# A change to a kernel

A Trainium2 kernel in raw Bass. Each change is traced through the code before it is run; then its result is given, and at the end why.

## The inputs

From the reference program:

~~~python
kernel_name = 'mk_decoder_postln_d2_seqx_r4_847a3f'
~~~

The reference program's inputs, by name, type and shape:

~~~text
x: float32 [16, 128, 512]
ctx_512: float32 [16, 128, 128]
L0_attn_wq: float32 [512, 512]
L0_attn_bq: float32 [512]
L0_attn_wk: float32 [128, 512]
L0_attn_bk: float32 [128]
L0_attn_wv: float32 [128, 512]
L0_attn_bv: float32 [128]
L0_attn_wo: float32 [512, 512]
L0_attn_bo: float32 [512]
L0_xattn_Wq: float32 [2048, 512]
L0_xattn_w_kc_q: float32 [16, 128, 384]
L0_xattn_w_kc_kv: float32 [16, 128, 128]
L0_xattn_W_qr: float32 [16, 384, 64]
L0_xattn_W_kr: float32 [16, 128, 64]
L0_xattn_Wo: float32 [512, 2048]
L0_ffn_w1: float32 [1408, 512]
L0_ffn_w2: float32 [1408, 512]
L0_ffn_w3: float32 [512, 1408]
L1_attn_Wqkv: float32 [512, 1536]
L1_attn_bqkv: float32 [1536]
L1_attn_Wout: float32 [512, 512]
L1_attn_bout: float32 [512]
L1_attn_slopes: float32 [16]
L1_xattn_Wq: float32 [512, 512]
L1_xattn_Wkv_expand: float32 [1024, 128]
L1_xattn_Wout: float32 [512, 512]
L1_ffn_gate_weight: float32 [8, 512]
L1_ffn_gate_up_weights: float32 [8, 704, 512]
L1_ffn_down_weights: float32 [8, 512, 352]
L1_ffn_shared_gate_up: float32 [1408, 512]
L1_ffn_shared_down: float32 [512, 704]
~~~

## The kernel

This version passes the check below. Parts that the changes do not touch are left out, as marked.

~~~python
import concourse.bass as bass
from concourse import mybir
from contextlib import ExitStack
F32 = mybir.dt.float32
F32R = mybir.dt.float32r
U32 = mybir.dt.uint32
ALU = mybir.AluOpType
ACT = mybir.ActivationFunctionType
AX = mybir.AxisListType.X
P = 128
B = 16
DM = 512
C = DM // P
GT = 4
G = B // GT
N = GT * P
H = 16
D = DM // H
# ... lines 19 to 41 left out
        self.S, self.xth, self.xtl, self.bank_of = S, xth, xtl, bank_of
        self.full, self.hi, self.lo = sem("xt_full"), sem("xt_hi"), sem("xt_lo")
    def on_pe(self, pe, t):
        S = self.S
# ... lines 46 to 82 left out
class Late:
    def __init__(self, S, sb, sem, rows):
        self.S, self.rows = S, rows
# ... lines 86 to 95 left out
    def on_dve_normalize(self, dve):
        for k, (st, row) in enumerate(zip(self.st, self.rows)):
            dve.wait_ge(self.rs, k + 1)
            x = self.S.X[:, row, :]
            dve.tensor_scalar(x, x, st.mv[:, 0:1], st.rs[:, 0:1], ALU.subtract, ALU.mult).then_inc(self.normed, 1)
# ... lines 101 to 115 left out
class Phase:
# ... lines 117 to 120 left out
    def sb(self, name, shape, dt=F32):
        return self.ctx.enter_context(self.nc.sbuf_tensor(f"{self.name}_{name}", shape, dt))
# ... lines 123 to 159 left out
def attention_phase(nc, S, kind, w):
# ... lines 161 to 163 left out
    soft = kind != "decay"
    bias = kind != "causal"
    scale = D ** -0.5
    NPP = 2 if soft else 4
    with Phase(nc, kind) as phase:
# ... lines 169 to 184 left out
        pt = sb("pt", [P, 2, H, P])
# ... lines 186 to 189 left out
        if soft:
            pr = sb("pr", [P, 2, 8, P])
            nb = sb("nb", [P, 2, 8])
            sums, rec = sb("sums", [P, 2, H]), sb("rec", [P, 2, H])
            spread = sb("spread", [P, DM])
            rts, on = sb("rts", [P, DM]), sb("on", [P, 2, DM])
            maskr, identr = sb("maskr", [P, P], F32R), sb("identr", [P, P], F32R)
# ... lines 197 to 201 left out
        if bias:
# ... lines 203 to 210 left out
        if kind == "decay":
            dec = sb("dec", [P, H, P])
# ... lines 213 to 219 left out
        else:
            ws = [pr[:, :, :, :].rearrange("p s h n -> p (s h n)"), pt[:, 1, :, :].rearrange("p h n -> p (h n)")]
            turn_q = pt[:, 1, 8:8 + C + 1, :]
# ... lines 223 to 232 left out
        s_full, max_done, exp_done = sem("s_full"), sem("max_done"), sem("exp_done")
        pt_full, pt_done, rec_done, spread_done = sem("pt_full"), sem("pt_done"), sem("rec_done"), sem("spread_done")
# ... lines 235 to 247 left out
        if soft:
# ... lines 249 to 257 left out
        for b in range(B + 2):
            for h in range(2):
                if b < B:
                    plan.append(("S", b, h))
                if soft and h == 0 and b >= 2:
# ... lines 263 to 271 left out
                if kind == "gqa" and b < B - GT and 2 * (b % GT) + h == 2 * GT - 1:
                    plan.append(("v", b // GT + 1, 1))
                if kind == "gqa" and b < B and (2 * b + h) % 8 in (2, 4, 6):
                    plan.append(("mag", b // GT, (2 * b + h) % 8 // 2 - 1))
                if soft:
                    if h == 0 and 1 <= b <= B:
                        plan += [("T", b - 1, 1), ("rec", b - 1, 0)]
                    if h == 0 and b >= 2:
                        plan.append(("out", b - 2, 0))
                    if h == 0 and 1 <= b <= B:
                        plan.append(("rt", b - 1, 0))
                    if kind == "gqa" and (b, h) == (GT, 0):
                        plan.append(("kr", 0, 0))
                    if h == 1 and b < B:
                        plan.append(("T", b, 0))
                    if h == 1 and 1 <= b <= B:
                        plan.append(("pv", b - 1, 0))
                elif 1 <= b <= B:
                    plan.append(("pv" if h == 0 else "out", b - 1, 0))
        act_plan = list(plan)
        for k, e in enumerate(act_plan):
            j = k
            while e[0] in ("x", "c", "nx", "nc") and act_plan[j - 1][0] in ("S", "lo"):
                act_plan[j], act_plan[j - 1] = act_plan[j - 1], act_plan[j]
                j -= 1
        banked = [e for e in plan if e[0] in ("x", "c", "q", "k", "v", "rt", "pv", "out", "nx", "nc", "nq", "nk", "nv")]
        place = {e: k for k, e in enumerate(banked)}
        by_act = [e for e in banked if e[0] == "rt" or kind == "decay" and e[0] == "k"]
        by_dve = [e for e in banked if e not in by_act]
        act_frees = {e: k + 1 for k, e in enumerate(by_act)}
        dve_frees = {e: k + 1 for k, e in enumerate(by_dve)}
        halved = [e for e in banked if e[0] in ("x", "c", "nx", "nc") or not soft and e[0] == "pv"]
        hi_of = {e: k + 1 for k, e in enumerate(halved)}
        def bank_of(e):
            return S.bank[8 - NPP + place[e] % NPP]
        def wait_freed(eng, e):
            if e in act_frees:
                eng.wait_ge(free_a, act_frees[e])
            else:
                eng.wait_ge(free_d, dve_frees[e])
        def unit_banks(h):
            return S.psum[:, 2 * h:2 * h + 2, :].rearrange("p a (j n) -> p (a j) n", n=P)
        def tokens(b):
            return slice((b % GT) * P, (b % GT + 1) * P)
        loads = []
        if bias:
            loads += [(bqk[:, :], w["bqk"]), (bvr[:, :], w["bv"]), (bor[:, :], w["bo"])]
        if kind == "gqa":
            loads += [(bsw[:, :], w["bqk_swapped"]), (brp[:, :, :], S.rope_cols)]
        if kind == "decay":
            loads += [(slp[:, :], w["slopes"])]
        n_loads = len(loads)
        blocks = ExitStack()
        block = blocks.enter_context(nc.Block())
        @block.sync
        def _(sp):
            for c in range(C if kind != "causal" else 0):
                sp.dma_start(ws[0][:, c * DM:(c + 1) * DM], w["q"][:, c, :]).then_inc(wq_in[c], 16)
            if kind == "causal":
                sp.dma_start(ws[1][:, :], w["o"].rearrange("p c n -> p (c n)")).then_inc(ws_in[1], 16)
                sp.dma_start(cs[:, :, :], S.ctx_dram).then_inc(x_in[0], 16)
            for p, (src, hi, lo) in enumerate(pieces):
                if p == 0 or kind == "causal":
                    continue
                if kind == "gqa" and p >= 2:
                    sp.wait_ge(ws_turned, C + p - 2)
                elif p == 2:
                    sp.wait_ge(wq_lo, C)
                elif p == 3:
                    sp.wait_ge(ws_lo, 1)
                n = src.shape[1] * src.shape[2]
                sp.dma_start(ws[p % 2][:, 0:n], src.rearrange("p c n -> p (c n)")).then_inc(ws_in[p % 2], 16)
                if kind == "gqa" and p >= 1:
                    sp.dma_start(S.X[:, p * GT:(p + 1) * GT, :], S.x_dram[:, p * GT:(p + 1) * GT, :]).then_inc(x_in[p], 16)
                if kind == "gqa" and p == 1:
                    for dst, src in loads:
                        sp.dma_start(dst, src).then_inc(const_in, 16)
                    for dst, src in S.tables:
                        sp.dma_start(dst[:, :], src).then_inc(S.loaded, 16)
            if kind == "gqa":
                sp.dma_start(S.ahead.kr, S.latent["kr"]).then_inc(kr_in, 16)
                sp.dma_start(S.ahead.kv[:, :, :], S.ctx_dram).then_inc(S.kv_in, 16)
                sp.dma_start(S.ahead.fold[0][:, :], S.latent["fold"][0]).then_inc(S.fold_in[0], 16)
                sp.wait_ge(kr_lo, 1)
                sp.dma_start(S.ahead.fold[1][:, :], S.latent["fold"][1]).then_inc(S.fold_in[1], 16)
                sp.wait_ge(S.loaded, 16 * len(S.tables))
            if kind == "decay":
                sp.wait_ge(zero_set, 1)
                with sp.Fori(0, SLOTS // P) as i:
                    for slots in (S.x_slots, S.y_slots):
                        rows = slots.rearrange("(i p) n -> i p n", p=P)[bass.ds(i, 1)].rearrange("o p n -> (o p) n")
                        sp.dma_start(rows, zeros[:, :]).then_inc(slots_zero, 16)
                sp.dma_start(S.s_slots.rearrange("(p i) n -> p (i n)", p=P), zeros[:, 0:TILES]).then_inc(slots_zero, 16)
# ... lines 365 to 371 stand in the diff
        @block.gpsimd
        def _(pool):
            if kind == "decay":
                pool.memset(zeros[:, :], 0.0).then_inc(zero_set, 1)
            if kind == "causal":
                late.on_pool(pool)
            if bias:
                pool.wait_ge(const_in, 16 * n_loads)
            def bias_row(b, h):
                pool.wait_ge(pp_full, place[("x", b, h)] + 1)
                row = S.X[:, GT * b + h, :]
                pool.tensor_tensor(out=row, in0=row, in1=bor[:, :], op=ALU.add).then_inc(x_biased, 1)
            for k, (what, b, h) in enumerate(plan):
                if kind == "decay" and (what, b, h) == ("q", 0, 1):
                    late.on_pool(pool)
                if bias and (what, b, h) == ("S", 0, 0):
                    for _, g, i in [e for e in plan[:k] if e[0] == "x"]:
                        bias_row(g, i)
                if what == "x" and bias and k > plan.index(("S", 0, 0)):
                    bias_row(b, h)
                elif what == "rec":
                    pool.wait_ge(rec_done, b + 1)
                    if b >= 1:
                        pool.wait_ge(pp_full, place[("rt", b - 1, 0)] + 1)
                    by_head = rec[:, b % 2, :].rearrange("p (r j) -> p j r", j=4).unsqueeze(3).broadcast_to((P, 4, 4, D))
                    pool.tensor_copy(spread[:, :].rearrange("p (j r d) -> p j r d", r=4, d=D), by_head).then_inc(spread_done, 1)
                elif what == "out" and b < normed_here:
                    pool.wait_ge(ve_done, b + 1)
                    pool.tensor_tensor(out=st[b % 2].rs[:, :], in0=st[b % 2].ve[:, :], in1=S.mhalf[:, :],
                                       op=ALU.pow).then_inc(rs_done, 1)
        @block.scalar
        def _(act):
            ac = Chain(act, act_chain)
            if kind == "gqa":
                act.dma_start(turn_q, S.rope_turn).then_inc(turn_in, 16)
            else:
                for dst, src in loads:
                    act.dma_start(dst, src).then_inc(const_in, 16)
# ... lines 410 to 426 left out
            def constants():
                if soft:
                    if kind == "gqa":
                        act.wait_ge(S.loaded, 16 * len(S.tables))
                    act.activation(identr[:, :], S.ident[:, :], ACT.Copy).then_inc(const_hi, 1)
                    act.activation(maskr[:, :], (S.tril if kind == "gqa" else S.causal)[:, :], ACT.Copy).then_inc(const_hi, 1)
                if loads:
                    act.wait_ge(const_in, 16 * len(loads))
                if kind == "decay":
                    ac.link(act.activation(nslp[:, :], slp[:, :], ACT.Copy, scale=-1.0))
                    for r in range(4):
                        for j in range(4):
                            a = act.activation(dec[:, 4 * r + j, :], S.dist[:, :], ACT.Exp,
# ... lines 440 to 442 left out
                act.dma_start(tw[:, :, :, :], S.ternary[:, :, :, g * P:(g + 1) * P]).then_inc(tw_in, 16)
            if kind == "causal":
                constants()
            for e in act_plan:
                what, b, h = e
                if what in ("x", "c", "nx", "nc"):
                    act.wait_ge(pp_full, place[e] + 1)
                    dst = xgh[:, :, h * P:(h + 1) * P] if what in ("x", "nx") else four(cgh)
                    act.activation(dst, four(bank_of(e)), ACT.Copy).then_inc(pp_hi, 1)
                elif what == "nwq":
                    act.wait_ge(next_q_in, 16)
                    for c in range(C):
                        act.activation(wqh[:, c, :], next_q[:, c * DM:(c + 1) * DM], ACT.Copy).then_inc(next_q_hi, 1)
                elif what == "nwkv":
                    act.wait_ge(next_kv_in, 32)
                    for i, hi in enumerate((nkh, nvh)):
                        act.activation(hi[:, 0, :], next_kv[:, i, :], ACT.Copy).then_inc(next_kv_hi, 1)
                elif what == "wo":
                    act.wait_ge(ws_in[1], 16)
                    act.activation(flat(woh), ws[1], ACT.Copy).then_inc(ws_hi, 1)
                elif what in "qkv" and b == 0 and h == 0:
                    if what == "q":
                        split_q()
                        if kind == "gqa":
                            ternary_quarter(0)
                    split("qkv".index(what) + 1)
                    if what == "v":
                        constants()
                if what == "k" and e in act_frees:
                    act.wait_ge(pp_full, place[e] + 1)
                    act.activation(kt[:, b % 2, h, :], bank_of(e), ACT.Identity,
                                   bias=bqk[:, 4 + h:5 + h]).then_inc(free_a, 1)
                elif what == "S" and soft:
                    u = 2 * b + h
                    act.wait_ge(max_done, u + 1)
                    if u >= 2:
                        act.wait_ge(pt_full, u - 1)
                    elif kind == "gqa":
                        act.wait_ge(ws_lo, 2)
                    for c in range(8):
                        a = act.activation(pr[:, h, c, :], S.bank[2 * h + c // 4][:, (c % 4) * P:(c % 4 + 1) * P], ACT.Exp,
                                           bias=nb[:, h, c:c + 1], accum_out=sums[:, b % 2, 8 * h + c:8 * h + c + 1])
                    a.then_inc(exp_done, 1)
                elif what == "mag":
                    if h == 0:
                        act.wait_ge(tw_in, 16 * (b + 1))
                    act.activation(tw[:, :, h, :], tw[:, :, h, :], ACT.Abs,
                                   accum_out=S.tern_part[:, 3 * b + h:3 * b + h + 1]).then_inc(tw_summed, 1)
                    if h == 2 and b < G - 1:
                        act.wait_ge(tw_summed, 3 * b + 3)
                        ternary_quarter(b + 1)
                elif what == "kr":
                    act.wait_ge(kr_in, 16)
                    act.activation(S.ahead.krh[:, :], S.ahead.kr, ACT.Copy).then_inc(kr_hi, 1)
                elif what == "rt":
                    act.wait_ge(pp_full, place[e] + 1)
                    act.activation(rts[:, :], bank_of(e), ACT.Copy).then_inc(free_a, 1)
                elif what == "pv":
                    if soft:
                        wait_freed(act, e)
                        act.activation(oth[:, b % 2, :], on[:, b % 2, :], ACT.Copy).then_inc(oth_done, 1)
                    else:
                        act.wait_ge(pp_full, place[e] + 1)
                        act.activation(oth[:, b % 2, :], bank_of(e), ACT.Copy).then_inc(pp_hi, 1)
        @block.vector
        def _(dve):
            ch = Chain(dve, dve_chain)
            def split(p):
                src, hi, lo = pieces[p]
                n = src.shape[1] * src.shape[2]
                dve.wait_ge(ws_hi, p)
                if kind == "gqa" and p == 1:
                    whole = S.bank[4]
                else:
                    dve.wait_ge(ws_in[p % 2], 16 * (p // 2 + p % 2))
                    whole = ws[p % 2][:, 0:n]
                dve.tensor_tensor(flat(lo), whole, f32(flat(hi)), ALU.subtract).then_inc(ws_lo, 1)
            def constants():
                if kind == "decay":
                    dve.wait_ge(const_hi, 1)
                    upper16 = S.upper[:, :].unsqueeze(1).broadcast_to((P, H, P))
                    ch.link(dve.tensor_tensor(dec[:, :, :], dec[:, :, :], upper16, ALU.mult))
            def normalize(b):
# ... lines 526 to 528 left out
                dve.tensor_scalar(row, row, s.mv[:, 0:1], s.rs[:, 0:1], ALU.subtract, ALU.mult).then_inc(x_normed, 1)
# ... lines 530 to 540 left out
            def biases():
                ch.link(dve.tensor_tensor(bt[:, :], bqk[:, :], brp[:, 0, :], ALU.mult))
                ch.link(dve.tensor_tensor(bsw[:, :], bsw[:, :], brp[:, 1, :], ALU.mult))
                ch.link(dve.tensor_tensor(bqk[:, :], bsw[:, :], bt[:, :], ALU.add))
            for e in plan:
# ... lines 546 to 575 left out
                bank = bank_of(e) if e in place else None
                if what == "nq":
                    dve.tensor_scalar(qt[:, 0, h, :], bank, scale, None, ALU.mult).then_inc(free_d, 1)
                elif what == "nk":
                    dve.tensor_copy(kt[:, 0, h, :], bank).then_inc(free_d, 1)
                elif what == "nv":
                    dve.tensor_copy(v[:, 0, h, :], bank).then_inc(free_d, 1)
                elif what in ("x", "c", "nx", "nc"):
                    dve.wait_ge(pp_hi, hi_of[e])
                    cols = slice(h * P, (h + 1) * P)
                    hi, lo = (xgh[:, :, cols], xgl[:, :, cols]) if what in ("x", "nx") else (four(cgh), four(cgl))
                    dve.tensor_tensor(lo, four(bank), f32(hi), ALU.subtract).then_inc(free_d, 1)
                elif what == "q":
                    dst = qt[:, b % 2, h, :]
                    if kind == "gqa":
                        a = dve.tensor_scalar(dst, bank, bqk[:, h:h + 1], scale, ALU.add, ALU.mult)
                    elif kind == "decay":
                        a = dve.tensor_scalar(dst, bank, bqk[:, h:h + 1], None, ALU.add)
                    else:
                        a = dve.tensor_scalar(dst, bank, scale, None, ALU.mult)
                    a.then_inc(free_d, 1)
                elif what == "k" and e in dve_frees:
                    dst = kt[:, b % 2, h, :]
                    if bias:
                        a = dve.tensor_scalar(dst, bank, bqk[:, 4 + h:5 + h], None, ALU.add)
                    else:
                        a = dve.tensor_copy(dst, bank)
                    a.then_inc(free_d, 1)
                elif what == "v" and kind == "gqa" and h == 0:
                    dve.tensor_scalar(vt[:, :], bank, bvr[:, 0:1], None, ALU.add).then_inc(free_d, 1)
                elif what == "v" and kind == "gqa":
                    dve.tensor_copy(v[:, b % 2, :, :], four(bank)).then_inc(free_d, 1)
                elif what == "v":
                    dst = v[:, b % 2, h, :]
                    if bias:
                        a = dve.tensor_tensor(dst, bank[:, 0:vw], bvr[:, :], ALU.add)
                    else:
# ... lines 613 to 622 stand in the diff
                    dve.wait_ge(kr_hi, 1)
                    dve.tensor_tensor(S.ahead.krl[:, :], S.ahead.kr, f32(S.ahead.krh[:, :]), ALU.subtract).then_inc(kr_lo, 1)
                elif what == "T":
                    dve.wait_ge(pt_full, u + 1)
                    if kind == "gqa" and u == 2:
                        dve.wait_ge(ws_lo, 3)
                    dve.tensor_copy(pt[:, b % 2, 8 * h:8 * h + 8, :], unit_banks(2)).then_inc(pt_done, 1)
                elif what == "rec":
                    dve.wait_ge(exp_done, 2 * b + 2)
                    dve.reciprocal(rec[:, b % 2, :], sums[:, b % 2, :]).then_inc(rec_done, 1)
                elif what == "pv" and soft:
                    dve.wait_ge(free_a, act_frees[("rt", b, 0)])
                    dve.tensor_tensor(on[:, b % 2, :], bank, rts[:, :], ALU.mult).then_inc(free_d, 1)
                elif what == "pv":
                    dve.wait_ge(pp_hi, hi_of[e])
                    dve.tensor_tensor(otl[:, b % 2, :], bank, f32(oth[:, b % 2, :]), ALU.subtract).then_inc(free_d, 1)
                elif what == "lo":
                    dve.wait_ge(oth_done, b + 1)
                    dve.tensor_tensor(otl[:, b % 2, :], on[:, b % 2, :], f32(oth[:, b % 2, :]),
                                      ALU.subtract).then_inc(otl_done, 1)
                elif what == "out":
                    row = S.X[:, b, :]
                    if bias:
                        dve.wait_ge(x_biased, b + 1)
                    dve.tensor_tensor(row, row, bank, ALU.add).then_inc(free_d, 1)
                    if b < normed_here:
                        dve.wait_ge(free_d, dve_frees[e])
                        norm_stats(dve, ch, row, st[b % 2], S).then_inc(ve_done, 1)
            if normed_here == B:
                normalize(B - 1)
        @block.tensor
        def _(pe):
            def turn_weights():
                pe.wait_ge(turn_in, 16)
                for c in range(C):
                    for j in range(C):
                        if c == 0:
                            pe.wait_ge(wq_in[j], 16)
                        m = pe.matmul(S.bank[c][:, j * P:(j + 1) * P], ws[0][:, j * DM + c * P:j * DM + (c + 1) * P],
                                      turn_q[:, j, :], start=True, stop=True)
                    m.then_inc(ws_turned, 1)
                pe.wait_ge(ws_in[1], 16)
                for c in range(C):
                    m = pe.matmul(S.bank[4][:, c * P:(c + 1) * P], ws[1][:, c * P:(c + 1) * P], turn_q[:, C, :],
                                  start=True, stop=True)
                m.then_inc(ws_turned, 1)
            if kind == "gqa":
                pe.wait_ge(S.ident_in, 16)
            for e in plan:
# ... lines 672 to 707 left out
                    for c in range(C):
                        m = pe.transpose(bank[:, c * P:(c + 1) * P], S.X[:, GT * b + h, c * P:(c + 1) * P], S.ident[:, :])
                elif what == "c":
                    if b == 1:
                        pe.wait_ge(x_in[0], 16)
                    for t in range(GT):
                        m = pe.transpose(bank[:, t * P:(t + 1) * P], cs[:, GT * b + t, :], S.ident[:, :])
                elif what in ("q", "k"):
                    if kind == "gqa" and e == ("q", 0, 0):
                        turn_weights()
                    if h == 0:
                        wait_freed(pe, ("c", b, 0) if what == "k" and kind == "causal" else ("x", b, GT - 1))
                        if b == 0 and what == "k":
                            pe.wait_ge(ws_lo, 1)
                    wh, wl = (wqh, wql) if what == "q" else (wkh, wkl)
                    src = [(cgh[:, :], cgl[:, :])] if what == "k" and kind == "causal" else \
                        [(xgh[:, c, :], xgl[:, c, :]) for c in range(C)]
                    for c, (xh, xl) in enumerate(src):
                        if b == 0 and h == 0 and what == "q":
                            pe.wait_ge(wq_lo, c + 1)
                        m = products(pe, bank, wh[:, c, cols], wl[:, c, cols], xh, xl, c == 0, c == len(src) - 1)
                elif what == "v" and kind == "gqa":
                    if h == 0:
                        if b == 0:
                            pe.wait_ge(ws_lo, 2)
                        for c in range(C):
                            m = products(pe, bank, wvh[:, c, :], wvl[:, c, :], xgh[:, c, :], xgl[:, c, :], c == 0, c == C - 1)
                    else:
                        wait_freed(pe, ("v", b, 0))
                        for t in range(GT):
                            m = pe.transpose(bank[:, t * P:(t + 1) * P], vt[:, t * P:(t + 1) * P], S.ident[:, :])
                elif what == "v":
                    if h == 0 and b == 0:
                        pe.wait_ge(ws_lo, 2)
                    src = [(cgh[:, cols], cgl[:, cols])] if kind == "causal" else \
                        [(xgh[:, c, cols], xgl[:, c, cols]) for c in range(C)]
# ... lines 744 to 763 stand in the diff
                            dst = S.bank[r][:, j * P:(j + 1) * P]
                            if soft:
                                m = pe.matmul(dst, q, k, start=False, stop=j == 3)
                            else:
                                m = pe.matmul(dst, k, q, start=True, stop=True)
                    m.then_inc(s_full, 1)
                elif what == "T":
                    pe.wait_ge(exp_done, u + 1)
                    if u >= 1:
                        pe.wait_ge(pt_done, u)
                    for c in range(8):
                        m = pe.transpose(S.bank[4 + c // 4][:, (c % 4) * P:(c % 4 + 1) * P], pr[:, h, c, :], S.ident[:, :])
                    m.then_inc(pt_full, 1)
                elif what == "rt":
                    pe.wait_ge(spread_done, b + 1)
                    for j in range(4):
                        m = pe.transpose(bank[:, j * P:(j + 1) * P], spread[:, j * P:(j + 1) * P], S.ident[:, :])
                elif what == "pv":
                    pe.wait_ge(pt_done, 2 * b + 2)
                    if not (kind == "causal" and b < GT):
                        wait_freed(pe, ("v", b // GT, 1 if kind == "gqa" else b % GT))
                    for j in range(1 if kind == "gqa" else 4):
                        for r in range(4):
                            if kind == "gqa":
                                dst, at, p = bank[D * r:D * r + D, :], r, pt[:, b % 2, 4 * r:4 * r + 4, :]
                            else:
                                dst, at, p = bank[D * r:D * r + D, j * P:(j + 1) * P], 4 * j + r, pt[:, b % 2, 4 * r + j, :]
                            m = pe.matmul(dst, v[:, b // GT % 2, b % GT, at * D:at * D + D], p, start=True, stop=True)
                elif what == "out":
                    if soft:
                        pe.wait_ge(otl_done, b + 1)
                    else:
                        wait_freed(pe, ("pv", b, 0))
                    if b == 0:
                        pe.wait_ge(ws_lo, 1 if kind == "causal" else 3)
                    for j in range(C):
                        cols = slice(j * P, (j + 1) * P)
                        m = products(pe, bank, oth[:, b % 2, cols], otl[:, b % 2, cols], woh[:, j, :], wol[:, j, :],
                                     j == 0, j == C - 1)
                if e in place:
                    m.then_inc(pp_full, 1)
        blocks.close()
def latent_phase(nc, S, w):
    T = XH // 2
    GB = 2
# ... lines 809 to 811 left out
    with Phase(nc, "latent") as phase:
# ... lines 813 to 821 left out
        pr, pt = sb("pr", [P, 8, P]), sb("pt", [P, 8, P])
        cth, ctl = sb("cth", [P, 2, N], F32R), sb("ctl", [P, 2, N], F32R)
        fm = sb("fm", [P, 2, XR])
        nb, sums, rec = sb("nb", [P, 8]), sb("sums", [P, 8]), sb("rec", [P, 8])
# ... lines 826 to 831 left out
        t1, t2 = pt[:, 0:4, :], pt[:, 4:8, :]
        turned = {("fv", 0, 0): [(0, 2)], ("q", 0, 0): [(2, 6)], ("q", 0, 1): [(6, 10), (10, 14)], ("fv", 9, 0): [(14, 16)]}
        turns = [rows for part in turned.values() for rows in part]
# ... lines 835 to 838 left out
        s_full, max_done, exp_done, p_norm = sem("s_full"), sem("max_done"), sem("exp_done"), sem("p_norm")
        pt_full, pt_done, out_done, y_free = sem("pt_full"), sem("pt_done"), sem("out_done"), sem("y_free")
        ct_full, ct_hi, ct_lo = sem("ct_full"), sem("ct_hi"), sem("ct_lo")
        ve_done, rs_done, dve_chain = sem("ve_done"), sem("rs_done"), sem("dve_chain")
        heads = lambda g: [("c", g, 0), ("x", g, 0), ("x", g, 1)]
# ... lines 844 to 848 left out
        first = heads(0)[1:] + folds(0) + heads(0)[:1] + folds(1) + ks(0, 0, 1, 2, 3) + folds(2, 3) + qs(0, 0) + folds(4, 5, 6, 7) + qs(0, 1) + folds(8)
        fill = {0: (folds(9, 10), folds(11) + qs(0, 2)),
                1: (folds(12, 13), folds(14, 15) + qs(0, 3)),
                2: (heads(1)[:2], heads(1)[2:] + qs(1, 0)),
                3: (ks(1, 0) + qs(1, 1) + ks(1, 1), qs(1, 2))}
        for g in range(2, NG):
            k = 4 * (g - 1)
            fill |= {k: (heads(g)[:2], heads(g)[2:]), k + 1: (qs(g, 0), ks(g, 0, 1)),
                     k + 2: (qs(g, 1), qs(g, 2)), k + 3: (ks(g, 2, 3), qs(g, 3))}
        fill[4] = (ks(1, 2, 3) + qs(1, 3), heads(2)[:2])
        fill[5] = (heads(2)[2:] + qs(2, 0), ks(2, 0, 1))
        plan = list(first)
        for k in range(len(units) + 2):
# ... lines 862 to 866 left out
            if k < 2:
# ... lines 868 to 874 left out
                continue
# ... lines 876 to 912 left out
        def pair(i):
            return S.psum[:, 2 * i:2 * i + 2, :].rearrange("p a (j n) -> p (a j) n", n=P)
# ... lines 915 to 968 left out
        def _(act):
            act.dma_start(kvr[:, :, :], S.kv_rope).then_inc(kvr_in, 16)
            for e in plan:
# ... lines 972 to 985 left out
                elif what in ("E0", "E1"):
                    u = turn[(b, i)]
                    x = int(what == "E1")
                    if x == 0:
                        act.wait_ge(max_done, u + 1)
                        if u:
                            act.wait_ge(pt_full, u)
                    for j in range(4):
                        c = 4 * x + j
                        a = act.activation(pr[:, c, :], S.bank[x][:, j * P:(j + 1) * P], ACT.Exp,
                                           bias=nb[:, c:c + 1], accum_out=sums[:, c:c + 1])
                    if x:
                        a.then_inc(exp_done, 1)
                elif what == "T":
# ... lines 1000 to 1003 left out
                    act.activation(pt[:, :, :], pair(1), ACT.Copy).then_inc(pt_done, 1)
        @block.vector
        def _(dve):
            ch = Chain(dve, dve_chain)
            def rotate(lo, hi):
                n = hi - lo
                rows, a1, a2 = kv[:, lo:hi, :], t1[:, 0:n, :], t2[:, 0:n, :]
                for s in range(2):
                    to, fro = (slice(k * (P // 2), (k + 1) * (P // 2)) for k in (s, 1 - s))
                    sn = kvr[:, 1, to].unsqueeze(1).broadcast_to((P, n, P // 2))
                    a = dve.tensor_tensor(a1[:, :, to], rows[:, :, fro], sn, ALU.mult)
                ch.link(a)
                ch.link(dve.tensor_tensor(a2, rows, kvr[:, 0, :].unsqueeze(1).broadcast_to((P, n, P)), ALU.mult))
                dve.tensor_tensor(rows, a1, a2, ALU.add).then_inc(kv_rot, 1)
            def normalize(k, b):
# ... lines 1019 to 1021 left out
                dve.tensor_scalar(row, row, s.mv[:, 0:1], s.rs[:, 0:1], ALU.subtract, ALU.mult)
            for e in plan:
# ... lines 1024 to 1026 left out
                for rows in turned.get(e, ()):
# ... lines 1028 to 1046 left out
                elif what in ("q", "k"):
                    dst = (qt if what == "q" else kt)[:, b % 2, 2 * i:2 * i + 2, :]
                    dve.wait_ge(pp_full, place[e] + 1)
                    dve.tensor_copy(dst, S.bank[bank_no[e]].rearrange("p (t n) -> p t n", n=NT)).then_inc(free_d, 1)
                elif what == "S":
                    dve.wait_ge(s_full, turn[(b, i)] + 1)
                    dve.tensor_reduce(nb[:, :], pair(0), AX, ALU.max, negate=True).then_inc(max_done, 1)
                elif what == "N":
                    dve.wait_ge(exp_done, turn[(b, i)] + 1)
                    ch.link(dve.reciprocal(rec[:, :], sums[:, :]))
                    dve.tensor_tensor(pr[:, :, :], pr[:, :, :], rec[:, :].unsqueeze(2).broadcast_to((P, 8, P)),
                                      ALU.mult).then_inc(p_norm, 1)
# ... lines 1059 to 1069 left out
        def _(pe):
            for e in plan:
# ... lines 1072 to 1118 left out
                elif what == "S":
                    u = turn[(b, i)]
                    if u:
                        pe.wait_ge(exp_done, u)
# ... lines 1123 to 1133 left out
                    m.then_inc(s_full, 1)
                elif what == "T":
# ... lines 1136 to 1142 left out
                    for c in range(8):
                        m = pe.transpose(S.bank[2 + c // 4][:, (c % 4) * P:(c % 4 + 1) * P], pr[:, c, :], S.ident[:, :])
                    m.then_inc(pt_full, 1)
                elif what in ("ct0", "ct1"):
                    x = int(what == "ct1")
                    pe.wait_ge(pt_done, turn[(b, i)] + 1)
                    pe.matmul(S.bank[2 + x], kv[:, b, :], pt[:, 4 * x:4 * x + 4, :].rearrange("p j t -> p (j t)"),
# ... lines 1150 to 1166 left out
def ternary_ffn_phase(nc, S, w):
    J = NF0
    with Phase(nc, "ternary") as phase:
# ... lines 1170 to 1240 left out
        def _(dve):
            ch = Chain(dve, dve_chain)
            dve.tensor_reduce(tot[:, :], S.tern_part[:, :].rearrange("p (g m) -> p m g", m=3), AX,
                              ALU.add).then_inc(summed, 1)
            dve.wait_ge(total, 1)
            for m in range(3):
                for s in range(2):
                    sign = 0.5 if s == 0 else -0.5
                    dve.tensor_scalar(thr[:, m, s:s + 1], yb[0][:, m:m + 1], sign / (F0 * DM), sign * 1e-8,
                                      ALU.mult, ALU.add).then_inc(thr_done, 1)
# ... lines 1251 to 1261 left out
            def normalize(g, i):
                row = S.X[:, g * GT + i, :]
                dve.wait_ge(rs_done, g * GT + (i + 1))
                dve.tensor_scalar(row, row, st[i].mv[:, 0:1], st[i].rs[:, 0:1], ALU.subtract, ALU.mult)
            def body(g, first):
                if not first:
                    ch.turn(0, g - 1, 2 * GT)
                for j in range(J + 1):
# ... lines 1270 to 1274 left out
                    if j < J:
# ... lines 1276 to 1279 left out
                        dve.tensor_tensor(hf[:, j % 2, :], sg[:, j % 2, :], up[j % 2][:, :], ALU.mult).then_inc(hf_done, 1)
# ... lines 1281 to 1301 left out
        def _(pe):
# ... lines 1303 to 1308 left out
            def body(g, first):
                toks = bass.ds(g * N, N)
                def ups(dst, m, j):
                    if first:
                        pe.wait_ge(quant, 3 * j + m + 1)
                    for c in range(C):
                        for n, x in enumerate((xth, xtl)):
                            a = pe.matmul(dst[:, :], wq[:, j, m, c * P:(c + 1) * P], x[:, c, toks],
# ... lines 1317 to 1350 left out
def shared_ffn_phase(nc, S, w):
# ... lines 1352 to 1360 left out
    with Phase(nc, "shared") as phase:
# ... lines 1362 to 1375 left out
        before, past = scratch[:, 0, :], scratch[:, :, :].rearrange("p a n -> p (a n)")[:, 0:TILES * E].rearrange("p (i e) -> p i e", e=E)
# ... lines 1377 to 1447 left out
        def _(act):
# ... lines 1449 to 1454 left out
            act.activation(ex[:, :, :], lg[:, :, :], ACT.Exp).then_inc(ex_done, 1)
# ... lines 1456 to 1481 left out
        def _(dve):
# ... lines 1483 to 1497 left out
            b8 = lambda t: t.unsqueeze(2).broadcast_to((P, B, E))
            by_tile = yb[2].rearrange("p (i g e) -> p g i e", i=GT, e=D)[:, :, :, 0:E]
            rc.link(dve.tensor_copy(lg[:, :, :].rearrange("p (g i) e -> p g i e", i=GT), by_tile))
            rc.link(dve.tensor_reduce(mx[:, :], lg[:, :, :], AX, ALU.max))
            dve.tensor_tensor(lg[:, :, :], lg[:, :, :], b8(mx[:, :]), ALU.subtract).then_inc(diff_done, 1)
            dve.wait_ge(ex_done, 1)
            rc.link(dve.tensor_reduce(mx[:, :], ex[:, :, :], AX, ALU.add))
            rc.link(dve.reciprocal(rec[:, :], mx[:, :]))
            rc.link(dve.tensor_tensor(ex[:, :, :], ex[:, :, :], b8(rec[:, :]), ALU.mult))
# ... lines 1507 to 1513 left out
            io = S.iota[:, :].unsqueeze(1).broadcast_to((P, B, E))
            for dst, op in ((low, ALU.min), (high, ALU.max)):
                a = dve.tensor_tensor(dst[:, :], ixf[:, :, 0], ixf[:, :, 1], op)
            rc.link(a)
            for dst, first in ((eq, low), (lg, high)):
                a = dve.tensor_tensor(dst[:, :, :], io, b8(first[:, :]), ALU.is_equal)
# ... lines 1520 to 1522 left out
            dve.tensor_reduce(count[:, :], given[:, :, :].rearrange("p t e -> p e t"), AX, ALU.add).then_inc(given_done, 1)
            weighed = (m8, given_ex)
            for dst, own in zip(weighed, (eq, lg)):
                a = dve.tensor_tensor(dst[:, :, :], ex[:, :, :], own[:, :, :], ALU.mult)
            rc.link(a)
            for k, dst in enumerate(weighed):
                dve.tensor_reduce(S.score[:, k * B:(k + 1) * B], dst[:, :, :], AX, ALU.add)
            low_part(0, CUT, C, 0)
            def positions():
                dve.wait_ge(route_in, 16)
                steps = route[:, 0:MOST].unsqueeze(1).broadcast_to((P, E, MOST))
# ... lines 1534 to 1536 left out
                rc.link(dve.tensor_tensor(pairs[:, :, :], end[:, :].unsqueeze(2).broadcast_to((P, E, MOST)), steps, ALU.is_gt))
                rc.link(dve.tensor_reduce(tiles[:, :], pairs[:, :, :], AX, ALU.add))
                rc.link(dve.tensor_tensor(pairs[:, :, 0:E], earlier, tiles[:, :].unsqueeze(1).broadcast_to((P, E, E)), ALU.mult))
                rc.link(dve.tensor_reduce(start[:, :], pairs[:, :, 0:E], AX, ALU.add))
                rc.link(dve.tensor_scalar(start[:, E - 1:E], tiles[:, E - 1:E], -1.0, float(TILES), ALU.mult, ALU.add))
                rc.link(dve.scalar_tensor_tensor(out=slot[:, :, :], in0=start[:, :].unsqueeze(1).broadcast_to((P, B, E)),
                                                 scalar=float(SN), in1=yb[0][:, 0:B * E].rearrange("p (t e) -> p t e", e=E),
                                                 op0=ALU.mult, op1=ALU.add))
                for k, own in ((0, eq), (1, lg)):
                    a = dve.tensor_tensor(own[:, :, :], own[:, :, :], slot[:, :, :], ALU.mult)
                rc.link(a)
                for k, own in ((0, eq), (1, lg)):
                    a = dve.tensor_reduce(posf[:, k, :], own[:, :, :], AX, ALU.add)
                rc.link(a)
                dve.tensor_copy(S.pos[:, :], posf[:, :, :].rearrange("p k t -> p (k t)")).then_inc(slots_done, 1)
            def owners():
                rc.link(dve.tensor_tensor(end[:, :], start[:, :], tiles[:, :], ALU.add))
                tile_ids = route[:, MOST + E * E:MOST + E * E + TILES]
                rc.link(dve.tensor_tensor(past[:, :, :], tile_ids.unsqueeze(2).broadcast_to((P, TILES, E)),
                                          end[:, :].unsqueeze(1).broadcast_to((P, TILES, E)), ALU.is_ge))
                rc.link(dve.tensor_reduce(owner[:, :], past[:, :, :], AX, ALU.add))
                rc.link(dve.tensor_scalar(owner[:, :], owner[:, :], E - 1.0, None, ALU.min))
                for k in range(2):
                    a = dve.tensor_scalar(turns[:, k, :], owner[:, :], 3.0 * k + 3.0, -3.0, ALU.is_ge, ALU.mult)
# ... lines 1561 to 1567 left out
            def body(s, last):
                if s == 1:
                    low_part(0, [0, WE], 0, B_DONE)
                for m in halves(dve, s):
                    t = m * Q
                    def sums(gg):
# ... lines 1574 to 1579 left out
                    for q in range(Q + 1):
# ... lines 1581 to 1586 left out
                        if q == J + 1:
                            sums(0)
                        if q < Q:
# ... lines 1590 to 1598 left out
                            dve.tensor_tensor(hf[r, q % 2, :], sg[r, q % 2, :], risen[r, :], ALU.mult).then_inc(hf_done, 1)
# ... lines 1600 to 1603 left out
                        if q == Q:
                            sums(1)
            over_experts(dve, body)
        @block.tensor
        def _(pe):
# ... lines 1609 to 1625 left out
            pe.matmul(yb[3], scratch[:, 0, :], S.ident[:, 0:1].broadcast_to((P, N)), start=True, stop=False)
# ... lines 1627 to 1629 left out
            def ranks():
                pe.wait_ge(given_done, 1)
                pe.matmul(yb[0][:, 0:B * E], before[:, :], given[:, :, :].rearrange("p t e -> p (t e)"), start=True, stop=False)
                for t in range(B - 1):
                    n = B - 1 - t
                    pe.matmul(yb[0][:, (t + 1) * E:B * E].rearrange("p (t e) -> p t e", e=E), S.ones_f[:, :],
                              given[:, t:t + 1, :].broadcast_to((P, n, E)), start=False, stop=t == B - 2)
                pe.matmul(yb[1][:, 0:E], S.ones_f[:, :], count[:, :], start=True, stop=True).then_inc(ranked, 1)
            def ups(dst, s, col, toks, first=False):
                for c in range(C):
                    if first:
                        pe.wait_ge(w_lo, c + 1)
                    m = products(pe, dst, up_w(weh, s, c, col), up_w(wel, s, c, col),
# ... lines 1643 to 1689 left out
def expert_ffn_phase(nc, S, w):
# ... lines 1691 to 1697 left out
    with Phase(nc, "expert") as phase:
# ... lines 1699 to 1756 left out
        def _(pool):
# ... lines 1758 to 1787 left out
            def norm(k):
                lo, hi = sets[k]
                pool.wait_ge(ve_done, k + 1)
                pool.tensor_tensor(out=rs[:, lo:hi], in0=ve[:, lo:hi], in1=S.mhalf[:, :].broadcast_to((P, hi - lo)),
# ... lines 1792 to 1804 left out
        def _(act):
# ... lines 1806 to 1831 left out
            for k, (lo, hi) in enumerate(sets):
                act.wait_ge(shift_done, k + 1)
                for t in range(lo, hi):
                    act.activation(S.X[:, t, :], S.X[:, t, :], ACT.Identity, scale=rs[:, t:t + 1],
                                   bias=shift[:, t:t + 1]).then_inc(x_done, 1)
        @block.vector
        def _(dve):
# ... lines 1839 to 1844 left out
            for i in range(TILES):
# ... lines 1846 to 1849 left out
                dve.tensor_tensor(hf[:, i % 2, :], sg[:, i % 2, :], up[i % 2][:, 0:F1], ALU.mult).then_inc(hf_done, 1)
# ... lines 1851 to 1860 left out
            def shifts(k):
                lo, hi = sets[k]
                dve.wait_ge(rs_done, k + 1)
                dve.scalar_tensor_tensor(out=shift[:, lo:hi], in0=mv[:, lo:hi, 0], scalar=-1.0, in1=rs[:, lo:hi],
                                         op0=ALU.mult, op1=ALU.mult).then_inc(shift_done, 1)
# ... lines 1866 to 1885 left out
        def _(pe):
# ... lines 1887 to 1900 left out
            def ups(dst, i, ring, col):
                for c in range(C):
                    at = c * 2 * F1 + col
                    m = products(pe, dst[:, 0:F1], xgh[:, i % 2, c, :], xgl[:, i % 2, c, :],
# ... lines 1905 to 1941 left out
def build(nc, a, out, phases=6):
    with ExitStack() as ctx:
        S = Shared()
        def sb(n, shape, dt=F32):
            return ctx.enter_context(nc.sbuf_tensor(n, shape, dt))
        S.psum = ctx.enter_context(nc.psum_tensor("banks", [P, 8, N], F32))
        S.bank = [S.psum[:, i, :] for i in range(8)]
        S.X = sb("X", [P, B, DM])
        S.ident, S.ones_f = sb("ident", [P, P]), sb("ones_f", [P, P])
        S.mhalf, S.iota = sb("mhalf", [P, 1]), sb("iota", [P, E])
        S.warm = sb("warm", [P, 1])
        S.tern_part = sb("tern_part", [P, 3 * G])
        S.dist = sb("dist", [P, P])
        S.x_dram = a[""]["x"].rearrange("b p n -> p b n")
        S.ctx_dram = a[""]["ctx"].rearrange("b p n -> p b n")
        S.out_dram = out.rearrange("b p n -> p b n")
        S.x_slots, S.y_slots = (nc.dram_tensor(n, (SLOTS, DM), F32).ap() for n in ("x_slots", "y_slots"))
        S.pos, S.free_at = sb("pos", [P, 2 * B], U32), sb("free_at", [P, E], U32)
        S.landed_at = sb("landed_at", [P, E], U32)
        S.s_slots = nc.dram_tensor("s_slots", (SLOTS, 1), F32).ap()
        S.ring, S.owner1 = sb("ring", [P, TILES], U32), sb("owner1", [P, TILES], U32)
        S.score = sb("score", [P, 2 * B])
        S.ternary = a["ternary"]["w"]
        S.rope_turn, S.rope_cols, S.kv_rope = a[""]["rope_turn"], a[""]["rope_cols"], a[""]["kv_rope"]
        S.latent = a["latent"]
        masks = ctx.enter_context(ExitStack())
        S.tril, S.upper, S.causal = (masks.enter_context(nc.sbuf_tensor(n, [P, P], F32)) for n in ("tril", "upper", "causal"))
        loaded, S.ones_set = ctx.enter_context(nc.semaphore("tables_in")), ctx.enter_context(nc.semaphore("ones_set"))
        S.x0_in = [ctx.enter_context(nc.semaphore(f"x0_in{i}")) for i in range(GT)]
        S.fold_in = [ctx.enter_context(nc.semaphore(f"fold_in{i}")) for i in range(2)]
        S.loaded, S.ident_in, S.kv_in = loaded, ctx.enter_context(nc.semaphore("ident_in")), ctx.enter_context(nc.semaphore("kv_in"))
        ahead = ctx.enter_context(ExitStack())
        S.ahead = Ahead(ahead, nc)
        S.tables = [(S.tril, a[""]["tril"]), (S.upper, a[""]["upper"]), (S.causal, a[""]["causal"]), (S.dist, a[""]["dist"]), (S.iota, a[""]["iota"])]
        with nc.Block() as block:
# ... lines 1977 to 1981 left out
            def _(act):
                act.dma_start(S.ident[:, :], a[""]["ident"]).then_inc(S.ident_in, 16)
                act.wait_ge(S.ones_set, 2)
                act.activation(S.warm[:, :], S.mhalf[:, :], ACT.Exp).then_inc(S.ones_set, 1)
# ... lines 1986 to 1999 left out
        S.pair, S.cross = Pair(pair, nc), a["cross1"]
# ... lines 2001 to 2022 left out
def layouts(i):
# ... lines 2024 to 2026 left out
    def rows(t):
        return np.ascontiguousarray(np.broadcast_to(t.reshape(1, -1), (P, t.size)))
# ... lines 2029 to 2072 left out
def tables():
# ... lines 2074 to 2087 left out
    turned = np.zeros((P, DM + P), f)
    turned[n % P, n] = qk[0]
    turned[(n ^ (D // 2)) % P, n] = qk[1]
# ... lines 2091 to 2093 left out
    earlier = np.arange(E)[:, None] > np.arange(E)[None, :]
    route = np.tile(np.concatenate([np.arange(MOST) * SN, earlier.reshape(-1), np.arange(TILES)]), (P, 1))
    o = {"expert.route": route, "ident": np.eye(P), "tril": np.where(d >= 0, 1.0, 0.0), "upper": np.where(d <= 0, 1.0, 0.0),
         "causal": np.where(d >= 0, 0.0, -1e38), "dist": np.maximum(-d, 0), "iota": np.tile(np.arange(E), (P, 1)),
         "rope_turn": turned.reshape(P, C + 1, P), "rope_cols": cols,
# ... lines 2099 to 2114 left out
~~~

## The check

Each version is built for the chip and then run in the instruction-level simulator with its race detector on. The run must end, and the outputs must be finite and agree with the reference within bounds. A version can fail by a data race, a semaphore race, a deadlock, NaN or inf, wrong values, a read of memory that it has not written, or a refusal by the build. The simulator fills memory that was never written with NaN and refuses most reads of bytes that still belong to an earlier tile. The race detector takes semaphore waits and drains, with what follows from them, as order. Queue order serves between TensorE's matmuls and transposes, except in the row-tile case below; on another engine it does not order a compute instruction's write after an earlier compute instruction's read, whatever the distance. It also counts as data races, when nothing orders them, two engines on one PSUM bank and 32-partition quadrant, reads included; two matmuls from different row tiles of one tiling mode into one bank and quadrant; and two Pool instructions in which different Q7 cores both read or both write the same 16 partitions, the cores being counted from each operand's start partition. A wait on an engine's compute instruction covers its earlier compute instructions. Most reads of SBUF or PSUM bytes last written under another tensor's name are refused, padding included.

## Change 1, to the kernel above

~~~diff
--- before.py
+++ after.py
@@ -365,7 +365,7 @@
                 sp.wait_ge(slots_zero, 32 * (SLOTS // P) + 16)
                 sp.dma_start(next_c, S.ctx_dram[:, 0:GT, :]).then_inc(next_c_in, 16)
                 sp.wait_ge(pp_full, place[("v", G - 1, GT - 1)] + 1)
-                sp.wait_ge(s_full, 2 * (B - GT))
+                sp.wait_ge(s_full, B - GT)
                 sp.dma_start(next_q, S.cross["q"].rearrange("p c n -> p (c n)")).then_inc(next_q_in, 16)
                 for i, n in enumerate("kv"):
                     sp.dma_start(next_kv[:, i, :], S.cross[n].rearrange("p c n -> p (c n)")).then_inc(next_kv_in, 16)
@@ -613,10 +613,10 @@
                         a = dve.tensor_copy(dst, bank[:, 0:vw])
                     a.then_inc(free_d, 1)
                 elif what == "S" and soft:
-                    dve.wait_ge(s_full, u + 1)
+                    dve.wait_ge(s_full, b + 1)
                     dve.tensor_reduce(nb[:, h, :], unit_banks(h), AX, ALU.max, negate=True).then_inc(max_done, 1)
                 elif what == "S":
-                    dve.wait_ge(s_full, u + 1)
+                    dve.wait_ge(s_full, b + 1)
                     dve.tensor_tensor(pt[:, b % 2, 8 * h:8 * h + 8, :], unit_banks(h), dec[:, 8 * h:8 * h + 8, :],
                                       ALU.mult).then_inc(pt_done, 1)
                 elif what == "kr":
@@ -744,20 +744,21 @@
                     for c, (xh, xl) in enumerate(src):
                         m = products(pe, bank[:, 0:vw], xh, xl, wvh[:, c, :], wvl[:, c, :], c == 0, c == len(src) - 1)
                 elif what == "S":
+                    if h == 1:
+                        continue
                     if u == 0 and soft:
                         pe.wait_ge(const_hi, 2)
                     if u % 8 == 0 and not (kind == "causal" and b == 0):
                         wait_freed(pe, ("q", b // GT, C - 1))
                         wait_freed(pe, ("k", b // GT, nk - 1))
-                    if u >= 2:
-                        pe.wait_ge(exp_done if soft else pt_done, u - 1)
+                    if b >= 1:
+                        pe.wait_ge(exp_done if soft else pt_done, u)
                     if soft:
-                        for x in range(2):
-                            pe.matmul(S.bank[2 * h + x], identr[:, :], maskr[:, :].unsqueeze(1).broadcast_to((P, 4, P)),
+                        for r in range(4):
+                            pe.matmul(S.bank[r], identr[:, :], maskr[:, :].unsqueeze(1).broadcast_to((P, 4, P)),
                                       start=True, stop=False)
                     for j in range(4):
-                        for x in range(2):
-                            r = 2 * h + x
+                        for r in range(4):
                             rows = slice(D * r, D * r + D)
                             q = qt[rows, b // GT % 2, j, tokens(b)]
                             k = kt[rows, b // GT % 2, j if nk > 1 else 0, tokens(b)]
~~~

### Trace

1. Hunks in order.
 - SP, decay only: the wait before the `next_q` and `next_kv` loads goes from `2 * (B - GT)` = 24 to `B - GT` = 12 on `s_full`.
 - DVE "S", soft and decay: `s_full` target goes from `u + 1` to `b + 1`; reads of `unit_banks(h)` are unchanged.
 - PE "S": h == 1 is skipped by `continue`. At h == 0 the wait becomes `u` when `b >= 1`, the mask goes into banks 0 to 3, and r runs 0 to 3. There is one `s_full` increment per b.

2. Counts. PE increments `s_full` once per b, so 16 in total. DVE waits for 1, 1, 2, 2, ..., 16, 16. The first S(0) gives 1, and both b=0 entries pass on it. The middle S(7) gives 8 and the last S(15) gives 16. SP waits for 12, which S(11) gives. No printed target exceeds 16. Only PE increments `s_full`, so no two sources can meet one wait. Other uses of `s_full` in lines left out cannot be checked.

3. Does `continue` drop anything needed? The skipped tail is `if e in place: m.then_inc(pp_full, 1)`, and "S" is not in `banked`, so no `pp_full` count is lost. Waits under `u % 8 == 0` belong to even u (0, 8, 16, 24), all with h == 0, so they still run. `const_hi` at u == 0 also has h == 0.

4. Are banks 0 to 3 free when S(b) starts in the soft kinds? PE waits `exp_done >= 2b`.
 - At b=1 this is 2: units 0 and 1 have been exponentiated, banks 0,1 and 2,3.
 - At b=7 it is 14, units 0 to 13. At b=15 it is 30, units 0 to 29.
 - ACT increments only after the eighth activation of the unit, and a wait on that compute instruction covers earlier compute instructions of that engine.
 - DVE's max of unit u precedes ACT's reads through `act.wait_ge(max_done, u + 1)`, so DVE's read is ordered too.
 A target left at u-1 would have exposed banks 2 and 3, but the diff uses u.

5. Decay: PE waits `pt_done >= 2b`. DVE increments `pt_done` in its only reader of `unit_banks(h)`, once per unit. S(1) waits 2, S(15) waits 30. All four banks have been read. Banked work uses banks 4 to 7 (NPP=4), apart from 0 to 3; in the soft kinds it uses 6 and 7, with T in 4 and 5.

6. First trip, gqa: `turn_weights` wrote banks 0 to 3 and 4. Are banks 2 and 3 still read when S(0) writes them sooner? The q projection waits `wq_lo, c + 1` up to 4 before finishing, and S(0) stands behind it in PE order. The subtraction producing `wq_lo` is in lines left out; by its name and index it is the last reader of bank c. Bank 4 is not touched by S.

7. Accumulation flags. For each bank the mask matmul has `start=True` and covers the whole bank; the Trainium skill's PSUM page says this clears the bits over the bank and the written quadrants. Four j matmuls with `start=False` then add on their own columns, and `stop=j == 3` closes. Four groups are open, but each in its own bank, so none clears another. In decay each matmul starts and stops; nothing accumulates, so cleared bits do no harm.

8. Row tiles. `rows` is 32r to 32r+31, bank is r. Thus row tile r alone writes bank r, as 2h+x did. Four row tiles now run side by side into four different banks. The mask uses all 128 rows, another tiling mode, and comes before the row tiles of its bank just as in the old form. No two row tiles of one mode meet in a bank. The start partitions 0, 32, 64 and 96 are legal.

9. Operands: q and k for unit (b,1) are read sooner. Both units of b use group b // 4, whose last q and k are awaited at b = 4g, except at b = 0 in the causal kind. b=4 waits for q(1,3) and the k of group 1. Rows 64 to 127 are written by the same full-height DVE or ACT instructions. Later overwrites follow `pp_full` of a later PE instruction, hence also the earlier read.

10. Deadlock? PE S(b) needs ACT exp(b-1,1). That one needs max(b-1,1), whose `s_full` target b came from S(b-1), and `pt_full >= 2b-2`, which T(b-2,1) gave at iteration b-1, before S(b). ACT's moved "x" entries wait for `pp_full` of PE work after S(b,0), yet exp(b-1,1) stands earlier in `act_plan`: at least T(b-1,0) lies between it and S(b,0), and the swap passes only "S" and "lo". Around S(0,0) and S(0,1) PE has no exp wait. T(b-1,1), later in the same iteration, already needed `exp_done` 2b. In decay S(b) needs `pt_done` 2b, DVE S(b-1,1), which needs `s_full` b. No cycle.

11. Does a weaker DVE wait lose an order? `s_full` of unit (b,1) once also covered PE work between the two halves.
 - `nb[:, h, :]`: its last reader was exp of unit u-2, at most 2b-1, covered by S(b)'s wait.
 - `pr[:, h]`: ACT waits `pt_full, u - 1`, so T(u-2) is done.
 - Decay `pt[:, b % 2, 8:16]` is read by pv(b-2), issued at iteration b-1, before S(b); `s_full >= b+1` covers it. b=2 against pv(0): pv(0) sits in iteration 1. b=15 against pv(13): iteration 14.
 - Soft `pt` writes follow `pt_full, u + 1`, unchanged.

12. SP's 12 now arrives after S(11) at h == 0, earlier than old 24. Same score reads are complete: batches 0 to 11, groups 0 to 2. PE work between the old halves is projections, covered if at or before v(3,3) by the `pp_full` wait, and pv(10), which reads `v` and `pt`. If `next_q` lay there, pv(11) would have been exposed even under 24. The definition of `next_q` is left out; its 2048 floats per partition equal one slot of `qt`, and slot 0's last reader would be S(11). This closes as far as printed lines go.

13. Weighing. Bank reuse, counts, flags, row tiles and the wait graph all close. The riskiest new access is the write of banks 2 and 3 at h == 0, closed by `pe.wait_ge(exp_done if soft else pt_done, u)` with u = 2b. What remains is the unseen placement of `next_q` and any unseen `s_full` use. The forecast is that the version passes.

Verdict before the run: it passes the check (chance of passing: 86 in 100).

### Result

The version passed the check. It also gave the right result on a Trainium2 chip.

## Why change 1 passed

A near version failed with a data race:

~~~text
PsumBankConflict: PSUM bank conflict (core 0): PE WRITE(banks) and the earlier DVE READ(banks) both use PSUM bank 0, partitions 0-31, and nothing orders them: the earlier instruction is DVE instruction #26 and engine PE is only synchronized with DVE instructions through #25.
Prior Instruction I-743 : DVE TensorReduce wait:S[gqa_s_full]>=1 out=[dt.float32@gqa_nb_set:[[16, 128], [1, 8]]] in=[dt.float32@banks_set:[[4096, 128], [512, 4], [128, 2], [1, 128]]] op=AluOpType.max axis=AxisListType.X negate=True  update:S[gqa_max_done]++1
[cut]
~~~

From that version to this one (the hunks that bear on the fault; 3 others are left out):

~~~diff
--- before.py
+++ after.py
@@ -310,10 +310,6 @@
             else:
                 eng.wait_ge(free_d, dve_frees[e])
-        def unit_scores(h):
-            return S.psum[:, 0:4, h * 2 * P:(h + 1) * 2 * P]
-        def by_strip(heads, h):
-            return heads.rearrange("p (r j) n -> p r j n", j=4)[:, :, 2 * h:2 * h + 2, :]
-        def score_of(h, r, i):
-            return S.bank[r][:, (2 * h + i) * P:(2 * h + i + 1) * P]
+        def unit_banks(h):
+            return S.psum[:, 2 * h:2 * h + 2, :].rearrange("p a (j n) -> p (a j) n", n=P)
         def tokens(b):
             return slice((b % GT) * P, (b % GT + 1) * P)
@@ -620,12 +614,10 @@
                     a.then_inc(free_d, 1)
                 elif what == "S" and soft:
-                    dve.wait_ge(s_full, u + 1)
-                    dve.tensor_reduce(nb[:, h, :].rearrange("p (r j) -> p r j", j=2),
-                                      unit_scores(h).rearrange("p r (j n) -> p r j n", n=P), AX, ALU.max,
-                                      negate=True).then_inc(max_done, 1)
+                    dve.wait_ge(s_full, b + 1)
+                    dve.tensor_reduce(nb[:, h, :], unit_banks(h), AX, ALU.max, negate=True).then_inc(max_done, 1)
                 elif what == "S":
-                    dve.wait_ge(s_full, u + 1)
-                    dve.tensor_tensor(by_strip(pt[:, b % 2, :, :], h), unit_scores(h).rearrange("p r (j n) -> p r j n", n=P),
-                                      by_strip(dec[:, :, :], h), ALU.mult).then_inc(pt_done, 1)
+                    dve.wait_ge(s_full, b + 1)
+                    dve.tensor_tensor(pt[:, b % 2, 8 * h:8 * h + 8, :], unit_banks(h), dec[:, 8 * h:8 * h + 8, :],
+                                      ALU.mult).then_inc(pt_done, 1)
                 elif what == "kr":
                     dve.wait_ge(kr_hi, 1)
@@ -754,4 +745,6 @@
                         m = products(pe, bank[:, 0:vw], xh, xl, wvh[:, c, :], wvl[:, c, :], c == 0, c == len(src) - 1)
                 elif what == "S":
+                    if h == 1:
+                        continue
                     if u == 0 and soft:
                         pe.wait_ge(const_hi, 2)
@@ -759,20 +752,20 @@
                         wait_freed(pe, ("q", b // GT, C - 1))
                         wait_freed(pe, ("k", b // GT, nk - 1))
-                    if u >= 2:
-                        pe.wait_ge(exp_done if soft else pt_done, u - 1)
+                    if b >= 1:
+                        pe.wait_ge(exp_done if soft else pt_done, u)
                     if soft:
                         for r in range(4):
-                            pe.matmul(S.bank[r][:, h * 2 * P:(h + 1) * 2 * P], identr[:, :],
-                                      maskr[:, :].unsqueeze(1).broadcast_to((P, 2, P)), start=True, stop=False)
-                    for i in range(2):
+                            pe.matmul(S.bank[r], identr[:, :], maskr[:, :].unsqueeze(1).broadcast_to((P, 4, P)),
+                                      start=True, stop=False)
+                    for j in range(4):
                         for r in range(4):
-                            j = 2 * h + i
                             rows = slice(D * r, D * r + D)
                             q = qt[rows, b // GT % 2, j, tokens(b)]
                             k = kt[rows, b // GT % 2, j if nk > 1 else 0, tokens(b)]
+                            dst = S.bank[r][:, j * P:(j + 1) * P]
                             if soft:
-                                m = pe.matmul(score_of(h, r, i), q, k, start=False, stop=i == 1)
+                                m = pe.matmul(dst, q, k, start=False, stop=j == 3)
                             else:
-                                m = pe.matmul(score_of(h, r, i), k, q, start=True, stop=True)
+                                m = pe.matmul(dst, k, q, start=True, stop=True)
                     m.then_inc(s_full, 1)
                 elif what == "T":
~~~

The easiest place to break is PE's single write of banks 0 to 3 at h == 0 while DVE or ACT still reads the previous batch's scores. `pe.wait_ge(exp_done if soft else pt_done, u)` with u = 2b holds it: both earlier units are finished. `if h == 1: continue` leaves no PE score write between the two halves, whose readers use separate bank pairs.

The near version's `unit_scores(h)` gave each half 256 columns of all four banks. The message names DVE's reduce waiting `gqa_s_full` >= 1, the maximum of unit (0,0), over all four banks. The PE write is likely the mask matmul of S(0,1) into `S.bank[r][:, h * 2 * P:(h + 1) * 2 * P]`. There u = 1, so `if u >= 2` skips the wait, and even for larger u the target `u - 1` leaves the preceding unit open. The columns were disjoint, the bank and quadrant were not.

The deciding rule is in the message and in the Trainium skill's PSUM page: engines must be kept apart by bank and 32-partition quadrant, reads included, not by address. How the near version would behave on a chip is not run.

The trace in hindsight. The forecast was right. Step 4 decided it: `exp_done` >= 2b covers units 0 to 2b-1, that is 2 at b=1 and 30 at b=15; step 5 does the same for decay through `pt_done`. 

Step 2 left unseen uses of `s_full`, step 6 took the last reader of each bank from the name `wq_lo`, and step 12 guessed where `next_q` lies. The pass shows that none of these trips the check. It does not print the `next_q` placement, and it does not show by which line the banks of `turn_weights` are released.

To carry over. When a change regroups which PSUM banks a unit of work fills, list for each bank and quadrant the last reader on another engine, and check that the writer's wait count covers that reader at the first trips too; disjoint columns of one bank do not separate two engines.
